# Sharing one PSUM bank of spread keys between the Vector and Scalar look-ups, and moving the point where the next batch's keys are spread

A Trainium2 kernel in raw Bass, reviewed for correctness before it was run.

## The reference

~~~python
import numpy as np
import jax
import jax.numpy as jnp
def _softmax(x, axis=-1):
    return jax.nn.softmax(x, axis=axis)
def _gelu(x):
    return jax.nn.gelu(x, approximate=True)
def _silu(x):
    return jax.nn.silu(x)
def _sigmoid(x):
    return jax.nn.sigmoid(x)
def _layernorm(x, axis=-1, eps=1e-05):
    m = jnp.mean(x, axis=axis, keepdims=True)
    v = jnp.var(x, axis=axis, keepdims=True)
    return (x - m) / jnp.sqrt(v + eps)
def _scatter_add(tgt, idx, src, axis=0):
    return tgt.at[idx].add(src)
def _segment_sum(src, seg, n):
    return jax.ops.segment_sum(src, seg, n)
kernel_name = 'mk_gnn_resnorm_d1_gnn_r8_849a8b'
def setup_inputs(seed: int=0):
    np.random.seed(seed)
    _w = jnp.asarray
    def _rec_inputs():
        import jax
        import jax.numpy as jnp
        _gk = jax.random.key(seed)
        x = -0.0005121 + 1.001 * jax.random.normal(jax.random.fold_in(_gk, 1), (12500, 32), jnp.float32)
        src = jax.random.randint(jax.random.fold_in(_gk, 2), (400000,), 0, 12500, jnp.int32)
        dst = jax.random.randint(jax.random.fold_in(_gk, 3), (400000,), 0, 12500, jnp.int32)
        _o = jnp.argsort(dst, stable=True)
        src = src[_o]
        dst = dst[_o]
        edge_attr_32 = -9.77346e-05 + 0.999888 * jax.random.normal(jax.random.fold_in(_gk, 12), (400000, 32), jnp.float32)
        return (x, src, dst, edge_attr_32)
    x, src, dst, edge_attr_32 = _rec_inputs()
    def _L0_gnn_setup():
        import jax, jax.numpy as jnp
        import numpy as np
        N_NODES = 12500
        N_EDGES = 200000
        D = 32
        key = jax.random.key(seed)
        k1, k2, k3, k4, k5 = jax.random.split(key, 5)
        node_inputs = jax.random.normal(k1, (N_NODES, D), dtype=jnp.float32)
        edge_inputs = jax.random.normal(k2, (N_EDGES, D), dtype=jnp.float32)
        src = jax.random.randint(k3, (N_EDGES,), 0, N_NODES, dtype=jnp.int32)
        dst = jax.random.randint(k4, (N_EDGES,), 0, N_NODES, dtype=jnp.int32)
        lim = 1.0 / np.sqrt(D)
        W = jax.random.uniform(k5, (D, D), minval=-lim, maxval=lim, dtype=jnp.float32)
        b = jnp.zeros((D,), dtype=jnp.float32)
        eps = jnp.zeros((1,), dtype=jnp.float32)
        return {'node_inputs': node_inputs, 'edge_inputs': edge_inputs, 'src': src, 'dst': dst, 'W': W, 'b': b, 'eps': eps}
    _L0_gnn_all = _L0_gnn_setup()
    _L0_gnn_in = {k: v for k, v in _L0_gnn_all.items() if k in ('W', 'b', 'eps')}
    del _L0_gnn_all
    return {'x': x, 'src': src, 'dst': dst, 'edge_attr_32': edge_attr_32, 'L0_gnn_W': _L0_gnn_in['W'], 'L0_gnn_b': _L0_gnn_in['b'], 'L0_gnn_eps': _L0_gnn_in['eps']}
def reference(x, src, dst, edge_attr_32, L0_gnn_W, L0_gnn_b, L0_gnn_eps):
    import jax
    import jax.numpy as jnp
    def _L0_gnn_ref(node_inputs, edge_inputs, src, dst, W, b, eps):
        import jax, jax.numpy as jnp
        import numpy as np
        N_NODES = 12500
        N_EDGES = 200000
        D = 32
        msg = jax.nn.relu(node_inputs[src] + edge_inputs)
        agg = jax.ops.segment_sum(msg, dst, num_segments=N_NODES)
        h = (1.0 + eps[0]) * node_inputs + agg
        return h @ W.T + b
    x = _layernorm(x + _L0_gnn_ref(x, edge_attr_32, src, dst, L0_gnn_W, L0_gnn_b, L0_gnn_eps), axis=-1)
    return x
_drawn_inputs = setup_inputs
def setup_inputs(seed=0):
    import zlib
    import numpy as np
    out = dict(_drawn_inputs(seed))
    spreads = {'L0_gnn_b': (0.0, 0.708)}
    factors = {}
    for name, (base, spread) in spreads.items():
        noise = np.random.default_rng([zlib.crc32(name.encode()), seed]).standard_normal(out[name].shape)
        drawn = base * np.exp(spread * noise) if base else spread * noise
        out[name] = jnp.asarray(drawn.astype(out[name].dtype))
    for name, factor in factors.items():
        out[name] = (out[name] * factor).astype(out[name].dtype)
    return out
~~~

## The kernel before

This version passed the check below.

Parts that the change does not touch are left out, as marked.

~~~python
import concourse.bass as bass
from concourse import mybir
from collections import namedtuple
from contextlib import ExitStack
Step = namedtuple("Step", "b slot use first last looks looks_on turns")
P = 128
PARTS = 3
FEATURES = 3
def gnn_kernel(nc, x, src, dst, edge, weight, bias, eps, out):
    F32, I32, BF16 = mybir.dt.float32, mybir.dt.int32, mybir.dt.bfloat16
    ALU, ACT, AX = mybir.AluOpType, mybir.ActivationFunctionType, mybir.AxisListType
    NODES, D = x.shape
    EDGES = src.shape[0]
    TILES = 23
    SHORT = EDGES // P % TILES
    BATCH, FIRST = P * TILES, P * SHORT
    BATCHES = (EDGES - FIRST) // BATCH + 1
    HALF = BATCHES // 2
    RING = 4
    PEEL = RING + 1
    LAST = (BATCHES - PEEL) % RING + RING
    ROUNDS = (BATCHES - PEEL - LAST) // RING
    ROW = TILES * D
    LOOK = 4
    POOLED = TILES - LOOK
    COLS = P * LOOK
    SIDE = P // D
    BLOCK = P * SIDE
    BLOCKS = -(-NODES // BLOCK)
    FULL = NODES // BLOCK
    REST = (NODES - FULL * BLOCK) // SIDE
    BY_ACT = 12
    BY_DVE = BLOCKS - BY_ACT
    AHEAD = 3
    WINDOW = 128
    WINDOWS = -(-NODES // WINDOW)
    PAD = (WINDOWS + 1) * WINDOW
    SUMS = PARTS * D
    MARK = 5
    MARKS = -(-TILES // MARK)
    SUM_EVERY, SIDE_AT, BACK_AT, SRC_AT = BLOCKS // MARKS, 6, 10, 22
    HIGH_AT, MID_AT, COPY_AT = 2, 7, 5
    CLEARS = 4
    MARK_AT, REST_AT, WINDOW_AT, LOW_AT = (3, 4, 6, 8, 9), 5, 7, 11
    NP = 125
    NT = NODES // NP
    TGROUP = 4
    OGROUP = 4
    ROUNDS_OUT = [(0, NT // SIDE % OGROUP)] + [(t, OGROUP) for t in range(NT % (OGROUP * SIDE), NT, OGROUP * SIDE)]
    LN_EPS = 1e-5
    ZRING = 4
    assert EDGES == FIRST + BATCH * (BATCHES - 1) and POOLED <= SHORT and PAD % CLEARS == 0 and 3 * CLEARS <= BY_ACT and BATCHES == 2 * HALF and HALF <= P
    assert NODES == NP * NT and NT % TGROUP == 0 and NT % SIDE == 0 and NT // SIDE % OGROUP > 0 and SUMS + D == P
    assert BLOCKS % MARKS == 0 and NODES % SIDE == 0
    by_act = [(i + 1) * BY_ACT // BLOCKS > i * BY_ACT // BLOCKS for i in range(BLOCKS)]
    act_blocks = [i for i in range(BLOCKS) if by_act[i]]
    dve_blocks = [i for i in range(BLOCKS) if not by_act[i]]
    src_v = src[FIRST:].rearrange("(b p j) -> b p j", p=P, j=TILES)
    src_rows = src[FIRST:].rearrange("(b e) -> b e", e=BATCH)
    dst_v = dst[FIRST:].rearrange("(b p j) -> p b j", p=P, j=TILES)
    dst_rows = dst[FIRST:].rearrange("(b e) -> b e", e=BATCH)
    edge_v = edge[FIRST:, :].rearrange("(b p j) f -> b p (j f)", p=P, j=TILES)
    src_first = src[0:FIRST].rearrange("(p j) -> p j", j=SHORT)
    dst_first = dst[0:FIRST].rearrange("(p j) -> p j", j=SHORT)
    edge_first = edge[0:FIRST, :].rearrange("(p j) f -> p (j f)", j=SHORT)
    x_v = x.rearrange("(p t) f -> p t f", t=NT)
    x_blocks = x[0:FULL * BLOCK, :].rearrange("(b p s) f -> p b (s f)", p=P, s=SIDE)
    x_rest = x[FULL * BLOCK:, :].rearrange("(p s) f -> p (s f)", s=SIDE)
    out_v = out.rearrange("(p t) f -> p t f", t=NT)
    base_dram = nc.dram_tensor("base_dram", [1, BATCHES], F32, kind="Internal").ap()
    feat_dram = nc.dram_tensor("feat_dram", [BATCHES, FEATURES, COLS], BF16, kind="Internal").ap()
    ctx = ExitStack()
    with ctx:
        def sb(name, shape, dt=F32):
            return ctx.enter_context(nc.sbuf_tensor(name, shape, dt))
        def ps(name):
            return ctx.enter_context(nc.psum_tensor(name, [P, 512], F32))
        def sem(name):
            return ctx.enter_context(nc.semaphore(name))
        index = [sb(f"index{s}", [P, TILES], I32) for s in range(RING)]
        rows = [sb(f"rows{s}", [P, ROW]) for s in range(RING)]
        msg = [sb(f"msg{s}", [P, ROW]) for s in range(RING)]
        msg_parts = [sb(f"msg_parts{s}", [P, TILES, PARTS, D], BF16) for s in range(2)]
        onehots = sb("onehots", [P, 2, TILES, WINDOW], BF16)
        onehot = [onehots[:, s, :, :] for s in range(2)]
        win = [ps(f"win{s}") for s in range(2)]
        parts = sb("parts", [P, BLOCKS, PARTS, P], BF16)
        keys = sb("keys", [P, BLOCKS])
        minus_keys = sb("minus_keys", [P, BLOCKS])
        feat = [sb(f"feat{s}", [P, COLS], BF16) for s in range(2)]
        spread = sb("spread", [P, 2, P], BF16)
        look = sb("look", [P, BLOCKS, COLS], BF16)
        side_of = sb("side_of", [P, 1])
        side_sb = sb("side_sb", [P, COLS])
        picked_sb = sb("picked_sb", [P, COLS])
        fold = sb("fold", [P, D])
        key_sb = sb("key_sb", [P, COLS])
        src_ps = ps("src_ps")
        act_ps = ps("act_ps")
        found_ps = [ps(f"found_ps{s}") for s in range(2)]
        back_ps = ps("back_ps")
        aggX = sb("aggX", [P, PAD])
        x_sb = sb("x_sb", [NP, NT, D])
        rel = sb("rel", [P, BATCHES, TILES])
        dst_sb = rel[:, :, :].bitcast(I32)
        base_all = sb("base_all", [P, BATCHES])
        base_row = sb("base_row", [1, BATCHES], I32)
        span_row = sb("span_row", [1, BATCHES])
        span_max = sb("span_max", [1, 1], I32)
        wb = sb("wb", [P, D])
        bias_row = sb("bias_row", [1, SIDE, D])
        bias_col = sb("bias_col", [P, 1])
        one_one = sb("one_one", [1, 1])
        x_stage = sb("x_stage", [P, BLOCKS, P])
        zeros = sb("zeros", [P, 1])
        dst_b = aggX[0:HALF, 0:2 * BATCH].rearrange("p (s e) -> p s e", s=2).bitcast(I32)
        src_b = look[0:HALF, :, :].rearrange("p b c -> p (b c)").bitcast(I32)[:, 0:2 * BATCH].rearrange("p (s e) -> p s e", s=2)
        hi_i, lo_i, side_i = (
            aggX[0:HALF, at:at + 2 * COLS].rearrange("p (s c) -> p s c", s=2).bitcast(I32)
            for at in range(2 * BATCH, 2 * BATCH + 3 * 2 * COLS, 2 * COLS))
        dmin = sb("dmin", [HALF, 2])
        dmax = sb("dmax", [HALF, 2])
        base_i = sb("base_i", [HALF, 2], I32)
        span = sb("span", [HALF, 2])
        feat_all = sb("feat_all", [HALF, 2, FEATURES, COLS], BF16)
        keys_i = sb("keys_i", [P, BLOCKS], I32)
        side_of_i = sb("side_of_i", [P, 1], I32)
        key_rows = sb("key_rows", [P, 1])
        iota_sb = sb("iota_sb", [P, WINDOW], I32)
        lane_i = sb("lane_i", [P, 1], I32)
        lane = sb("lane", [P, 1])
        ident = sb("ident", [P, P])
        scale = sb("scale", [P, 1])
        w_rep = sb("w_rep", [D, P])
        w_mean = sb("w_mean", [P, 1])
        ident_c = sb("ident_c", [P, D])
        bias_mean = sb("bias_mean", [1, 1])
        far = sb("far", [P, TILES])
        passes_done = sb("passes_done", [1, 1])
        lneps = sb("lneps", [NP, 1])
        iota = ps("iota")
        xT = win
        zT = win + [src_ps, iota]
        z = found_ps + [back_ps, act_ps]
        y_sb = x_sb
        var = sb("var", [NP, NT])
        rstd = sb("rstd", [NP, NT])
        zT_sb = rows
        sq = msg
        index_loaded = [sem(f"index_loaded{s}") for s in range(RING)]
        edges_loaded = [sem(f"edges_loaded{s}") for s in range(RING)]
        rows_gathered = [sem(f"rows_gathered{s}") for s in range(RING)]
        first_gathered = sem("first_gathered")
        gathers_started = sem("gathers_started")
        sums_ready = sem("sums_ready")
        sums_step = sem("sums_step")
        high_ready = sem("high_ready")
        rest_ready = sem("rest_ready")
        mid_ready = sem("mid_ready")
        msgs_ready = sem("msgs_ready")
        onehot_ready = sem("onehot_ready")
        win_ready = sem("win_ready")
        win_added = sem("win_added")
        feat_loaded = [sem(f"feat_loaded{s}") for s in range(2)]
        src_ready = sem("src_ready")
        keys_ready = sem("keys_ready")
        keys_copied = sem("keys_copied")
        side_ready = sem("side_ready")
        squared = sem("squared")
        look_act_ready = sem("look_act_ready")
        look_dve_ready = sem("look_dve_ready")
        look_used = sem("look_used")
        side_copied = sem("side_copied")
        picked = sem("picked")
        back_ready = sem("back_ready")
        dst_loaded = sem("dst_loaded")
        src_loaded = sem("src_loaded")
        x_loaded = sem("x_loaded")
        zeros_ready = sem("zeros_ready")
        aggX_cleared = sem("aggX_cleared")
        stage_cleared = sem("stage_cleared")
        bias_ready = sem("bias_ready")
        stage_loaded = sem("stage_loaded")
        weights_loaded = sem("weights_loaded")
        small_loaded = sem("small_loaded")
        spread_ready = sem("spread_ready")
        parts_ready = sem("parts_ready")
        feat_ready = sem("feat_ready")
        feat_written = sem("feat_written")
        bases_ready = sem("bases_ready")
        base_written = sem("base_written")
        base_rows_loaded = sem("base_rows_loaded")
        base_all_loaded = sem("base_all_loaded")
        iota_ready = sem("iota_ready")
        ident_ready = sem("ident_ready")
        setup_step = sem("setup_step")
        w_ready = sem("w_ready")
        wb_ready = sem("wb_ready")
        xT_ready = sem("xT_ready")
        x_copied = sem("x_copied")
        span_ready = sem("span_ready")
        agg_ready = sem("agg_ready")
        zT_ready = sem("zT_ready")
        zT_copied = sem("zT_copied")
        z_ready = sem("z_ready")
        sq_ready = sem("sq_ready")
        var_ready = sem("var_ready")
        std_ready = sem("std_ready")
        rstd_ready = sem("rstd_ready")
        out_ready = sem("out_ready")
        out_stored = sem("out_stored")
        far_loaded = sem("far_loaded")
# ... lines 213 to 268 left out
        def _(sp):
# ... lines 270 to 278 left out
            sp.wait_ge(feat_written, 16)
            sp.dma_start(feat[0][0:FEATURES, :], feat_of(0)).then_inc(feat_loaded[0], 16)
            def load(s):
                if not s.first:
# ... lines 283 to 289 left out
                if s.looks and not (s.first and s.slot == 0):
                    wait_count(sp, side_ready, s.b - 1)
                    sp.dma_start(feat[s.slot % 2][0:FEATURES, :], feat_of(s.b)).then_inc(feat_loaded[s.slot % 2], 16)
            def spread_bases():
                sp.wait_ge(bases_ready, 1)
# ... lines 295 to 321 left out
        def _(pool):
            nc.gpsimd.iota(iota_sb[:, :], pattern=[[1, WINDOW]], base=0, channel_multiplier=0).then_inc(iota_ready, 1)
            nc.gpsimd.iota(keys_i[:, :], pattern=[[P, BLOCKS]], base=0, channel_multiplier=1).then_inc(iota_ready, 1)
            nc.gpsimd.iota(lane_i[:, :], pattern=[[0, 1]], base=0, channel_multiplier=1).then_inc(iota_ready, 1)
            def gather_tiles(slot, tiles, done):
# ... lines 327 to 349 left out
        def _(dve):
# ... lines 351 to 356 left out
            nc.vector.memset(x_stage[:, FULL, :], 0.0).then_inc(stage_cleared, 1)
            nc.vector.memset(feat[0][:, :].bitcast(F32), 0.0)
            nc.vector.memset(feat[1][:, :].bitcast(F32), 0.0)
            nc.vector.memset(lneps[:, :], LN_EPS)
            nc.vector.memset(one_one[:, :], 1.0)
# ... lines 362 to 384 left out
            own(nc.vector.scalar_tensor_tensor(key_rows[:, :], ident[:, 0:1], float(P), ident[:, 1:2], ALU.mult, ALU.add))
            nc.vector.tensor_copy(spread[:, 0, :], key_rows[:, :].to_broadcast([P, P]))
            nc.vector.tensor_copy(spread[:, 1, :], ident[:, 2:3].to_broadcast([P, P])).then_inc(spread_ready, 1)
            dve.wait_ge(small_loaded, 32)
            nc.vector.tensor_scalar(scale[:, :], scale[:, :], 1.0, None, ALU.add)
# ... lines 390 to 393 left out
            dve.wait_ge(w_ready, 2)
            nc.vector.tensor_copy(bias_col[:, :], back_ps[:, D:D + 1])
            own(nc.vector.tensor_reduce(w_mean[:, :], back_ps[:, 0:D], AX.X, ALU.add))
            own(nc.vector.tensor_scalar(w_mean[:, :], w_mean[:, :], 1.0 / D, None, ALU.mult))
            own(nc.vector.tensor_scalar(wb[:, :], back_ps[:, 0:D], w_mean[:, 0:1], None, ALU.subtract))
            nc.vector.scalar_tensor_tensor(wb[SUMS:P, :], wb[SUMS:P, :], scale[SUMS:P, 0:1], ident_c[SUMS:P, :],
                                           ALU.mult, ALU.add).then_inc(wb_ready, 1)
# ... lines 401 to 414 left out
            def place_edges():
# ... lines 416 to 421 left out
                nc.vector.tensor_reduce(span_max[0:1, 0:1], span_row[0:1, :], AX.X, ALU.max).then_inc(span_ready, 1)
            def mark(slot2, which, tiles):
                shape = [P, tiles.stop - tiles.start, WINDOW]
                return nc.vector.tensor_tensor(
                    onehot[slot2][:, tiles, :], iota[:, 0:WINDOW].rearrange("p (o w) -> p o w", o=1).to_broadcast(shape),
                    which.to_broadcast(shape), ALU.is_equal)
            def mark_batch(b, slot, part):
                slot2, n = slot % 2, tiles_of(b)
                if part == 0:
                    wait_count(dve, win_ready, b - 1)
                tiles = slice(part * MARK, min((part + 1) * MARK, n))
                if tiles.start >= n:
                    return
                which = rel[:, bass.ds(row_of(b), 1), tiles].rearrange("p o j -> p (o j)").rearrange("p (j o) -> p j o", o=1)
                done = mark(slot2, which, tiles)
                if tiles.stop == n:
                    done.then_inc(onehot_ready, 1)
            def add_window(b, slot):
                base = dve.value_load(base_row[0:1, bass.ds(row_of(b), 1)], min_val=0, max_val=NODES - 1)
                dve.wait_ge(win_ready, b + 1)
                if isinstance(b, int) and b == 0:
                    dve.wait_ge(aggX_cleared, CLEARS)
                wait_count(dve, win_added, b)
                at = aggX[0:SUMS, bass.ds(base, WINDOW)]
                nc.vector.tensor_tensor(at, at, win[slot % 2][0:SUMS, 0:WINDOW], ALU.add).then_inc(win_added, 1)
            def add_rows(s):
                dve.wait_ge(rows_gathered[s.slot], s.use * (16 * POOLED) + 16 * POOLED)
                dve.wait_ge(edges_loaded[s.slot], s.use * 16 + 16)
                to, of = msg[s.slot], rows[s.slot]
                if s.first and s.slot == 0:
                    dve.wait_ge(first_gathered, 16 * (SHORT - POOLED))
                    all_of = slice(0, SHORT * D)
                    nc.vector.tensor_tensor(to[:, all_of], of[:, all_of], to[:, all_of], ALU.add).then_inc(sums_ready, 1)
                else:
                    got, looked_up = slice(0, POOLED * D), slice(POOLED * D, ROW)
                    nc.vector.tensor_tensor(to[:, got], of[:, got], to[:, got], ALU.add).then_inc(sums_step, 1)
                    dve.wait_ge(back_ready, s.b)
                    dve.wait_ge(sums_step, s.b)
                    nc.vector.tensor_tensor(to[:, looked_up], back_ps[:, 0:LOOK * D], to[:, looked_up], ALU.add).then_inc(sums_ready, 1)
            def rest(slot, n, done):
                nc.vector.scalar_tensor_tensor(messages(slot, n), messages(slot, n), 0.0, parts_of(slot, n, 0),
                                               ALU.max, ALU.subtract).then_inc(done, 1)
            def rest_of(b, slot):
                dve.wait_ge(high_ready, b + 1)
                rest(slot, tiles_of(b), rest_ready)
            def low(slot, n, done):
                nc.vector.tensor_tensor(parts_of(slot, n, 2), messages(slot, n), parts_of(slot, n, 1), ALU.subtract).then_inc(done, 1)
            def low_of(b, slot):
                dve.wait_ge(mid_ready, b + 1)
                low(slot, tiles_of(b), msgs_ready)
            def look_up(k, i):
                bl = dve_blocks[i]
                dve.wait_ge(src_ready, k + 1)
                wait_count(dve, look_used, (k - 1) * BLOCKS + bl + 1)
                nc.vector.tensor_scalar(look[:, bl, :], src_ps[:, :], keys[:, bl:bl + 1], None,
                                        ALU.is_equal).then_inc(look_dve_ready, 1)
            def pick(s):
                dve.wait_ge(side_copied, s.b + 1)
                dve.wait_ge(look_used, s.b * BLOCKS + BLOCKS)
                wait_count(dve, back_ready, s.b)
                nc.vector.scalar_tensor_tensor(picked_sb[:, :], side_sb[:, :], side_of[:, 0:1], found_ps[s.slot % 2][:, :],
                                               ALU.is_equal, ALU.mult).then_inc(picked, 1)
            def batch(s):
                if s.first and s.slot == 0:
                    add_rows(s)
                    for i in range(AHEAD):
                        look_up(0, i)
                if s.looks:
                    for i in range(AHEAD, BY_DVE):
                        look_up(s.b, i)
                        if reaches(s, 1):
                            if i in MARK_AT:
                                mark_batch(s.b - 1, s.slot - 1, MARK_AT.index(i))
                            if i == REST_AT:
                                rest_of(s.b - 1, (s.slot - 1) % RING)
                            if i == LOW_AT:
                                low_of(s.b - 1, (s.slot - 1) % RING)
                        if i == WINDOW_AT and reaches(s, 3):
                            add_window(s.b - 3, s.slot - 3)
                    if s.first and s.slot == 0:
                        find_bases()
                    if s.looks_on:
                        for i in range(AHEAD):
                            look_up(s.b + 1, i)
                    else:
                        for part in range(MARKS):
                            mark_batch(s.b, s.slot, part)
                    pick(s)
                    if s.first and s.slot == 0:
                        place_edges()
                    else:
                        add_rows(s)
                else:
                    add_window(s.b - 3, s.slot - 3)
                    rest_of(s.b - 1, (s.slot - 1) % RING)
                    for part in range(MARKS):
                        mark_batch(s.b, s.slot, part)
                    low_of(s.b - 1, (s.slot - 1) % RING)
                    add_window(s.b - 2, s.slot - 2)
# ... lines 521 to 565 left out
                if k >= 1:
                    t0, per = ROUNDS_OUT[k - 1]
                    t = slice(t0, t0 + per * SIDE)
                    dve.wait_ge(std_ready, k)
                    nc.vector.reciprocal(rstd[:, t], rstd[:, t]).then_inc(rstd_ready, 1)
                    dve.wait_ge(rstd_ready, k)
                    nc.vector.tensor_tensor(
                        y_sb[:, t, :].rearrange("p (r i) f -> p i r f", i=per), z_round(z_of(k - 1), per),
                        rstd[:, t].rearrange("p (i r o) -> p i r o", i=per, o=1).to_broadcast([NP, per, SIDE, D]),
                        ALU.mult).then_inc(out_ready, 1)
        @block.scalar
        def _(act):
            act.dma_start(x_sb[:, :, :], x_v).then_inc(x_loaded, 16)
            load_rows(act, dst_b, dst, dst_rows, dst_loaded)
            for r in range(P // D):
                act.dma_start(w_rep[:, r * D:(r + 1) * D], weight).then_inc(weights_loaded, 16)
            act.dma_start(scale[:, :], eps.rearrange("(a b) -> a b", a=1).to_broadcast([P, 1])).then_inc(small_loaded, 16)
            act.dma_start(bias_row[:, :, :], bias.rearrange("(a o f) -> a o f", a=1, o=1).to_broadcast([1, SIDE, D])).then_inc(small_loaded, 16)
            act.dma_start(dst_sb[:, 0:BATCHES - 1, :], dst_v).then_inc(base_all_loaded, 16)
            act.dma_start(dst_sb[:, BATCHES - 1, 0:SHORT], dst_first).then_inc(base_all_loaded, 16)
            for g in range(NT // TGROUP):
                act.wait_ge(xT_ready, g + 1)
                nc.scalar.copy(aggX_v[SUMS:P, g * TGROUP:(g + 1) * TGROUP, :], xT_group(g)).then_inc(x_copied, 1)
            def clear_sums(part):
                if part == 0:
                    act.wait_ge(zeros_ready, 1)
                    act.wait_ge(bases_ready, 1)
                n = PAD // CLEARS
                nc.scalar.copy(aggX[0:SUMS, part * n:(part + 1) * n], zeros[0:SUMS, :].to_broadcast([SUMS, n])).then_inc(aggX_cleared, 1)
            def high_of(b, slot):
                act.wait_ge(sums_ready, b + 1)
                wait_count(act, win_ready, b - 1)
                nc.scalar.activation(parts_of(slot, tiles_of(b), 0), messages(slot, tiles_of(b)), ACT.Relu).then_inc(high_ready, 1)
            def mid_of(b, slot):
                act.wait_ge(rest_ready, b + 1)
                nc.scalar.copy(parts_of(slot, tiles_of(b), 1), messages(slot, tiles_of(b))).then_inc(mid_ready, 1)
            def square(s, i):
                bl = act_blocks[i]
                wait_count(act, look_used, (s.b - 1) * BLOCKS + bl + 1)
                nc.scalar.activation(look[:, bl, :], key_sb[:, :], ACT.Square, bias=minus_keys[:, bl:bl + 1]).then_inc(squared, 1)
            def mark(s, i):
                bl = act_blocks[i]
                act.wait_ge(squared, s.b * BY_ACT + i + 1)
                nc.scalar.activation(look[:, bl, :], look[:, bl, :], ACT.Relu, scale=-2.0, bias=1.0).then_inc(look_act_ready, 1)
            def batch(s):
                if s.looks:
                    act.wait_ge(keys_ready, s.b + 1)
                    nc.scalar.copy(key_sb[:, :], act_ps[:, :]).then_inc(keys_copied, 1)
                    act.wait_ge(keys_copied, s.b + 1)
                    square(s, 0)
                    for i in range(BY_ACT):
                        if i + 1 < BY_ACT:
                            square(s, i + 1)
                        mark(s, i)
                        if s.first and s.slot == 1 and i % 3 == 1 and i // 3 < CLEARS:
                            clear_sums(i // 3)
                        if i == HIGH_AT and reaches(s, 1):
                            high_of(s.b - 1, (s.slot - 1) % RING)
                        if i == MID_AT and reaches(s, 1):
                            mid_of(s.b - 1, (s.slot - 1) % RING)
                        if i == COPY_AT:
                            act.wait_ge(side_ready, s.b + 1)
                            wait_count(act, picked, s.b)
                            nc.scalar.copy(side_sb[:, :], act_ps[:, :]).then_inc(side_copied, 1)
                else:
                    high_of(s.b - 1, (s.slot - 1) % RING)
                    mid_of(s.b - 1, (s.slot - 1) % RING)
                    nc.scalar.activation(rstd[:, 0:1], lneps[:, :], ACT.Sqrt)
                    high_of(s.b, s.slot)
                    mid_of(s.b, s.slot)
            batches(act, batch)
            act.wait_ge(span_ready, 1)
            reach = act.value_load(span_max[0:1, 0:1], min_val=0, max_val=NODES)
            with act.If(reach >= WINDOW):
                def split_far(b, n):
                    act.wait_ge(far_sums, b + 1)
                    nc.scalar.activation(parts_of(0, n, 0), messages(0, n), ACT.Relu).then_inc(far_high, 1)
                    act.wait_ge(far_rest, b + 1)
                    nc.scalar.copy(parts_of(0, n, 1), messages(0, n)).then_inc(far_mid, 1)
                split_far(0, SHORT)
                with act.Fori(0, BATCHES - 1) as row:
                    split_far(row + 1, TILES)
            rounds = len(ROUNDS_OUT)
            for k in range(rounds + 2):
                if k < rounds:
                    cols = ROUNDS_OUT[k][1] * NP
                    act.wait_ge(zT_ready, k + 1)
                    if k >= ZRING:
                        act.wait_ge(z_ready, k - ZRING + 1)
                    nc.scalar.activation(zT_sb[k % ZRING][:, 0:cols], zT[k % ZRING][:, 0:cols], ACT.Identity, bias=bias_col[:, 0:1]).then_inc(zT_copied, 1)
                if 1 <= k <= rounds:
                    act.wait_ge(z_ready, k)
                    if k > ZRING:
                        act.wait_ge(var_ready, k - ZRING)
                    nc.scalar.activation(sq_of(k - 1), z_of(k - 1), ACT.Square).then_inc(sq_ready, 1)
                if k >= 2:
                    t0, per = ROUNDS_OUT[k - 2]
                    t = slice(t0, t0 + per * SIDE)
                    act.wait_ge(var_ready, k - 1)
                    nc.scalar.activation(rstd[:, t], var[:, t], ACT.Sqrt, bias=lneps[:, 0:1], scale=1.0 / D).then_inc(std_ready, 1)
        @block.tensor
        def _(pe):
            pe.wait_ge(ident_ready, 1)
            pe.wait_ge(weights_loaded, 16 * (P // D))
            nc.tensor.matmul(back_ps[:, 0:D], w_rep[:, :], ident[0:D, 0:D], start=True, stop=True).then_inc(w_ready, 1)
            pe.wait_ge(bias_ready, 1)
            nc.tensor.matmul(back_ps[:, D:D + 1], bias_row[:, :, :].rearrange("o r f -> o (r f)"), one_one[:, :], start=True, stop=True).then_inc(w_ready, 1)
            pe.wait_ge(x_loaded, 16)
            for g in range(NT // TGROUP):
                if g >= 2:
                    pe.wait_ge(x_copied, g - 1)
                for t in range(TGROUP):
                    last = nc.tensor.transpose(xT[g % 2][0:D, t * NP:(t + 1) * NP], x_sb[:, g * TGROUP + t, :],
                                               ident[0:NP, 0:NP])
                last.then_inc(xT_ready, 1)
            def sum_tiles(slot2, tiles, n):
                for j in tiles:
                    last = nc.tensor.matmul(win[slot2][0:SUMS, 0:WINDOW], msg_parts[slot2][:, j, :, :].rearrange("p n f -> p (n f)"),
                                            onehot[slot2][:, j, :], start=(j == 0), stop=(j == n - 1))
                return last
            def sum_batch(b, slot, part):
                if part == 0:
                    wait_count(pe, win_added, b - 1)
                    pe.wait_ge(onehot_ready, b + 1)
                    pe.wait_ge(msgs_ready, b + 1)
                n = tiles_of(b)
                tiles = range(part * MARK, min((part + 1) * MARK, n))
                if tiles.start >= n:
                    return
                last = sum_tiles(slot % 2, tiles, n)
                if tiles.stop == n:
                    last.then_inc(win_ready, 1)
            def turn_back(s):
                pe.wait_ge(picked, s.b)
                pe.wait_ge(sums_ready, s.b)
                picked_v = picked_sb[:, :].rearrange("r (p j) -> r j p", j=LOOK)
                for j in range(LOOK):
                    last = nc.tensor.matmul(back_ps[:, j * D:(j + 1) * D], picked_v[:, j, :], fold[:, :], start=True, stop=True)
                last.then_inc(back_ready, 1)
            def spread_keys(k, slot2, turns):
                pe.wait_ge(feat_loaded[slot2], turns * 16 + 16)
                wait_count(pe, look_dve_ready, k * BY_DVE)
                nc.tensor.matmul(src_ps[:, :], spread[:, 0, :], feat[slot2][:, :], start=True, stop=True).then_inc(src_ready, 1)
                wait_count(pe, side_copied, k)
                nc.tensor.matmul(act_ps[:, :], spread[:, 0, :], feat[slot2][:, :], start=True, stop=True).then_inc(keys_ready, 1)
            def look_up(s):
                a = d = 0
                for bl in range(BLOCKS):
                    if bl % SUM_EVERY == 0 and reaches(s, 2):
                        sum_batch(s.b - 2, (s.slot - 2) % RING, bl // SUM_EVERY)
                    if bl == BACK_AT and reaches(s, 1):
                        turn_back(s)
                    if bl == SIDE_AT:
                        pe.wait_ge(keys_copied, s.b + 1)
                        nc.tensor.matmul(act_ps[:, :], spread[:, 1, :], feat[s.slot % 2][:, :], start=True, stop=True).then_inc(side_ready, 1)
                    if bl == SRC_AT and s.looks_on:
                        spread_keys(s.b + 1, (s.slot + 1) % 2, s.turns + s.slot % 2)
                    if bl == 0:
                        wait_count(pe, picked, s.b - 1)
                    if by_act[bl]:
                        a += 1
                        pe.wait_ge(look_act_ready, s.b * BY_ACT + a)
                    else:
                        d += 1
                        pe.wait_ge(look_dve_ready, s.b * BY_DVE + d)
                    for n in range(PARTS):
                        last = nc.tensor.matmul(found_ps[s.slot % 2][:, :], parts[:, bl, n, :], look[:, bl, :],
                                                start=(bl == 0 and n == 0), stop=(bl == BLOCKS - 1 and n == PARTS - 1))
                    last.then_inc(look_used, 1)
            def batch(s):
                if s.first and s.slot == 0:
                    pe.wait_ge(spread_ready, 1)
                    spread_keys(0, 0, 0)
                    pe.wait_ge(parts_ready, 1)
                    pe.wait_ge(wb_ready, 1)
                    pe.wait_ge(x_copied, NT // TGROUP)
                if s.looks:
                    look_up(s)
                else:
                    turn_back(s)
                    for b in range(BATCHES - 3, BATCHES):
                        for part in range(MARKS):
                            sum_batch(b, b % RING, part)
            batches(pe, batch)
            pe.wait_ge(span_ready, 1)
            reach = pe.value_load(span_max[0:1, 0:1], min_val=0, max_val=NODES)
            with pe.If(reach >= WINDOW):
                def sum_far(b, n):
                    with pe.Fori(0, WINDOWS) as w:
                        pe.wait_ge(far_msgs, b + 1)
                        pe.wait_ge(far_added, b * WINDOWS + w + 1)
                        pe.wait_ge(far_onehot, b * WINDOWS + w + 1)
                        sum_tiles(0, range(n), n).then_inc(far_win, 1)
                sum_far(0, SHORT)
                with pe.Fori(0, BATCHES - 1) as row:
                    sum_far(row + 1, TILES)
            pe.wait_ge(agg_ready, 1)
            for k in range(len(ROUNDS_OUT) + 1):
                if k < len(ROUNDS_OUT):
                    t0, per = ROUNDS_OUT[k]
                    if k >= ZRING:
                        pe.wait_ge(zT_copied, k - ZRING + 1)
                    for r in range(SIDE):
                        last = nc.tensor.matmul(zT[k % ZRING][r * D:(r + 1) * D, 0:per * NP], wb[:, :],
                                                aggX_v[:, t0 + r * per:t0 + (r + 1) * per, :], start=True, stop=True)
                    last.then_inc(zT_ready, 1)
                if k >= 1:
# ... lines 773 to 776 left out
                    for i in range(per):
                        last = nc.tensor.transpose(z[(k - 1) % ZRING][0:NP, i * P:(i + 1) * P], zT_sb[(k - 1) % ZRING][:, i * NP:(i + 1) * NP], ident[:, :])
                    last.then_inc(z_ready, 1)
def kernel(x, src, dst, edge_attr_32, L0_gnn_W, L0_gnn_b, L0_gnn_eps):
# ... lines 781 to 787 left out
    args = [nc.dram_tensor(n, a.shape, mb.dt.from_np(a.dtype), kind="ExternalInput").ap() for n, a in arrays.items()]
    out = nc.dram_tensor("out", list(x.shape), mb.dt.float32, kind="ExternalOutput").ap()
# ... lines 790 to 793 left out
~~~

## The change

Each look-up batch used to spread the same source keys into PSUM twice, once into `src_ps` for VectorE and once into `act_ps` for ScalarE. The new version spreads them once into `src_ps`. ScalarE copies that bank to `key_sb`, and VectorE starts its compares once the copy is done, so the two engines never read the bank together. The other bank becomes `side_ps` and holds only the side values, which removes one matmul per batch and the `keys_ready` semaphore. The spread for the next batch also starts earlier, at block 20 instead of 22.

~~~diff
--- before.py
+++ after.py
@@ -37,9 +37,9 @@
     PAD = (WINDOWS + 1) * WINDOW
     SUMS = PARTS * D
     MARK = 5
     MARKS = -(-TILES // MARK)
-    SUM_EVERY, SIDE_AT, BACK_AT, SRC_AT = BLOCKS // MARKS, 6, 10, 22
+    SUM_EVERY, SIDE_AT, BACK_AT, SRC_AT = BLOCKS // MARKS, 6, 10, 20
     HIGH_AT, MID_AT, COPY_AT = 2, 7, 5
     CLEARS = 4
     MARK_AT, REST_AT, WINDOW_AT, LOW_AT = (3, 4, 6, 8, 9), 5, 7, 11
     NP = 125
@@ -93,11 +93,11 @@
         side_of = sb("side_of", [P, 1])
         side_sb = sb("side_sb", [P, COLS])
         picked_sb = sb("picked_sb", [P, COLS])
         fold = sb("fold", [P, D])
+        src_ps = ps("src_ps")
         key_sb = sb("key_sb", [P, COLS])
-        src_ps = ps("src_ps")
-        act_ps = ps("act_ps")
+        side_ps = ps("side_ps")
         found_ps = [ps(f"found_ps{s}") for s in range(2)]
         back_ps = ps("back_ps")
         aggX = sb("aggX", [P, PAD])
         x_sb = sb("x_sb", [NP, NT, D])
@@ -140,9 +140,9 @@
         lneps = sb("lneps", [NP, 1])
         iota = ps("iota")
         xT = win
         zT = win + [src_ps, iota]
-        z = found_ps + [back_ps, act_ps]
+        z = found_ps + [back_ps, side_ps]
         y_sb = x_sb
         var = sb("var", [NP, NT])
         rstd = sb("rstd", [NP, NT])
         zT_sb = rows
@@ -162,9 +162,8 @@
         win_ready = sem("win_ready")
         win_added = sem("win_added")
         feat_loaded = [sem(f"feat_loaded{s}") for s in range(2)]
         src_ready = sem("src_ready")
-        keys_ready = sem("keys_ready")
         keys_copied = sem("keys_copied")
         side_ready = sem("side_ready")
         squared = sem("squared")
         look_act_ready = sem("look_act_ready")
@@ -470,9 +469,9 @@
                 dve.wait_ge(mid_ready, b + 1)
                 low(slot, tiles_of(b), msgs_ready)
             def look_up(k, i):
                 bl = dve_blocks[i]
-                dve.wait_ge(src_ready, k + 1)
+                dve.wait_ge(keys_copied, k + 1)
                 wait_count(dve, look_used, (k - 1) * BLOCKS + bl + 1)
                 nc.vector.tensor_scalar(look[:, bl, :], src_ps[:, :], keys[:, bl:bl + 1], None,
                                         ALU.is_equal).then_inc(look_dve_ready, 1)
             def pick(s):
@@ -608,10 +607,10 @@
                 act.wait_ge(squared, s.b * BY_ACT + i + 1)
                 nc.scalar.activation(look[:, bl, :], look[:, bl, :], ACT.Relu, scale=-2.0, bias=1.0).then_inc(look_act_ready, 1)
             def batch(s):
                 if s.looks:
-                    act.wait_ge(keys_ready, s.b + 1)
-                    nc.scalar.copy(key_sb[:, :], act_ps[:, :]).then_inc(keys_copied, 1)
+                    act.wait_ge(src_ready, s.b + 1)
+                    nc.scalar.copy(key_sb[:, :], src_ps[:, :]).then_inc(keys_copied, 1)
                     act.wait_ge(keys_copied, s.b + 1)
                     square(s, 0)
                     for i in range(BY_ACT):
                         if i + 1 < BY_ACT:
@@ -625,9 +624,9 @@
                             mid_of(s.b - 1, (s.slot - 1) % RING)
                         if i == COPY_AT:
                             act.wait_ge(side_ready, s.b + 1)
                             wait_count(act, picked, s.b)
-                            nc.scalar.copy(side_sb[:, :], act_ps[:, :]).then_inc(side_copied, 1)
+                            nc.scalar.copy(side_sb[:, :], side_ps[:, :]).then_inc(side_copied, 1)
                 else:
                     high_of(s.b - 1, (s.slot - 1) % RING)
                     mid_of(s.b - 1, (s.slot - 1) % RING)
                     nc.scalar.activation(rstd[:, 0:1], lneps[:, :], ACT.Sqrt)
@@ -704,21 +703,20 @@
                 last.then_inc(back_ready, 1)
             def spread_keys(k, slot2, turns):
                 pe.wait_ge(feat_loaded[slot2], turns * 16 + 16)
                 wait_count(pe, look_dve_ready, k * BY_DVE)
+                wait_count(pe, keys_copied, k)
                 nc.tensor.matmul(src_ps[:, :], spread[:, 0, :], feat[slot2][:, :], start=True, stop=True).then_inc(src_ready, 1)
-                wait_count(pe, side_copied, k)
-                nc.tensor.matmul(act_ps[:, :], spread[:, 0, :], feat[slot2][:, :], start=True, stop=True).then_inc(keys_ready, 1)
             def look_up(s):
                 a = d = 0
                 for bl in range(BLOCKS):
                     if bl % SUM_EVERY == 0 and reaches(s, 2):
                         sum_batch(s.b - 2, (s.slot - 2) % RING, bl // SUM_EVERY)
                     if bl == BACK_AT and reaches(s, 1):
                         turn_back(s)
                     if bl == SIDE_AT:
-                        pe.wait_ge(keys_copied, s.b + 1)
-                        nc.tensor.matmul(act_ps[:, :], spread[:, 1, :], feat[s.slot % 2][:, :], start=True, stop=True).then_inc(side_ready, 1)
+                        wait_count(pe, side_copied, s.b)
+                        nc.tensor.matmul(side_ps[:, :], spread[:, 1, :], feat[s.slot % 2][:, :], start=True, stop=True).then_inc(side_ready, 1)
                     if bl == SRC_AT and s.looks_on:
                         spread_keys(s.b + 1, (s.slot + 1) % 2, s.turns + s.slot % 2)
                     if bl == 0:
                         wait_count(pe, picked, s.b - 1)
~~~

## The check

The check is the build for the chip, then a run in the instruction-level simulator with its race detector on. The run must end, and the outputs must be finite and agree with the reference within bounds. The ways it can end:

A. it passes
B. a data race: two accesses to the same memory (SBUF, PSUM or DRAM) that nothing orders, a PSUM bank conflict among them
C. a semaphore race: a wait that different increments can meet, or an increment or clear that is not ordered with a wait and can change what the wait sees
D. deadlock or hang: instructions wait on each other for ever, whether the build finds the cycle, the simulator stops, or the run times out
E. NaN or inf turns up in an output or on the way
F. wrong values: finite, but they differ from the reference by more than the check allows
G. a read of memory that was never written or still holds another tile's data, or an access out of bounds
H. the build refuses the kernel: no space, an operand or instruction that the hardware rules do not allow, or a check of the builder such as low-precision accumulation
I. the chip stops the program with an error

## The review, before the run

Constants used below: `BATCHES` = 136, `BLOCKS` = 25, `BY_ACT` = 12, `BY_DVE` = 13. ACT blocks are 2, 4, …, 24 and DVE blocks are 0, 1, 3, 5, …, 23. `SUM_EVERY` = 5.

**`src_ps`.** PE writes it in `spread_keys(k)`. ACT reads it once per batch after `act.wait_ge(src_ready, s.b + 1)`. DVE reads it 13 times after `dve.wait_ge(keys_copied, k + 1)`.
- By the Trainium skill's PSUM page, two engines reading one bank and quadrant at once is already a collision. The `keys_copied` wait puts every DVE read after ACT's only read, so no overlap remains.
- The overwrite for batch b+1 waits for `look_dve_ready` at (b+1)·13 and `keys_copied` at b+1.
- DVE issues batch b's remaining ten look-ups before the three ahead for b+1. The count (b+1)·13 is therefore met by exactly batch b's reads.

**`side_ps`.** PE writes at `SIDE_AT` after `wait_count(pe, side_copied, s.b)`, and ACT reads after `side_ready` reaches s.b+1. Batch b's write therefore follows ACT's read of batch b-1. The old `keys_copied` wait there protected keys in the shared bank, and keys no longer go there.

**`feat`.** SP reloads a slot after `side_ready` reaches s.b-1, which is the side matmul of batch s.b-2. That matmul follows the key matmul of its batch on PE. PE has by then also waited for block 0's look-up, which waits for `keys_copied`, which waits for `src_ready`.

**Deadlock, the riskiest area.** DVE's look-ahead for b+1 now needs ACT to have entered batch b+1, so ACT must be able to finish batch b without anything DVE does later.
- ACT's batch b needs `sums_ready` ≥ b and `picked` ≥ b, both from DVE's batch b-1.
- It needs `rest_ready` ≥ b, which DVE supplies at i = 5, before the look-ahead.
- It needs `side_ready` from PE at block 6, and `look_used` values from batch b-1.
- None of these waits on `pick(b)` or `add_rows(b)`, which follow the look-ahead. `pick(b)` waits for all 25 blocks anyway.

**`SRC_AT` = 20.** PE now waits before block 20 for all 13 DVE look-ups of batch b, up to block 23.
- Those need only `look_used` from batch b-1 and ACT's `keys_copied` at b+1.
- The work interleaved with them needs `win_ready` ≥ b-2 (met in PE's batch b-1), `high_ready` and `mid_ready`.
- `mid_of` sits at ACT's i = 7, after the side copy at i = 5, which needs PE's block 6 and `picked` ≥ b from DVE's batch b-1. `low_of` at DVE's i = 11 therefore does not depend on block 20.
- `sum_batch` part 4 also falls on block 20, but stands before the spread in program order.
- The b+1 feature load waits for batch b-1's side matmul, well before this point.

**Start.** `spread_keys(0)` precedes PE's waits for `parts_ready`, `wb_ready` and `x_copied`. ACT reaches its first copy after the xT copies, and PE issues those transposes earlier. DVE's first look-ups therefore get `keys_copied` = 1. For batch 1, ACT copies the keys before `clear_sums`, and `find_bases` precedes the look-ahead, so `bases_ready` closes no cycle. ACT's first write into `look`, which overlays `src_b`, still follows the feature load through `src_ready`.

**End.** There are 135 look-up batches, and the last has `looks_on` false, so no extra spread is issued. The tail reuses `src_ps` in `zT` and `side_ps` in `z`. PE waits for `agg_ready`; DVE has by then waited for `keys_copied` (`look_up`) and `side_copied` (`pick`), so ACT's reads are ordered before the reuse.

**Other points.**
- `key_sb` is written and read only by ACT. `mark` waits for the last square before the next copy.
- Eight PSUM banks are allocated, as before: two `win`, `src_ps`, `side_ps`, two `found_ps`, `back_ps`, `iota`.
- Both old banks came from the same matmul operands, so the values are identical.
- `src_ready`, `keys_copied` and `side_copied` each have a single incrementing engine.

The least trusted place is the new chain PE spread, ACT copy, DVE look-ahead, together with the earlier PE wait. Traced through, it has no back edge. A leftover `act_ps` or `keys_ready` in an omitted line would stop the build, but the ACT code and nearly all of the PE code are visible and hold none.

A 0.92, B 0.02, C 0.01, D 0.025, E 0.003, F 0.007, G 0.003, H 0.01, I 0.002.

Forecast: A.

## The result

The version passed the check.

## Why

The change holds because each of the two banks has one writer, and every new reader or writer waits on a count that the previous user has already raised. No run with a part left out is shown, so the "would break" cases below are reasoning, not run.

**Two readers of `src_ps`.** ScalarE reads the bank once per look-up batch and raises `keys_copied` in `nc.scalar.copy(key_sb[:, :], src_ps[:, :]).then_inc(keys_copied, 1)`. VectorE starts each compare with `dve.wait_ge(keys_copied, k + 1)`, so its 13 reads come after that copy. Had the old wait on `src_ready` stayed, both engines could have read the bank together. The Trainium skill's PSUM page counts two reads by different engines in one bank and quadrant as a collision.

**Overwriting `src_ps`.** `spread_keys(b + 1)` waits for `look_dve_ready` at (b+1)·13. VectorE cannot reach that count with look-ahead work, because its look-ups for b+1 need `keys_copied` at b+2, which needs this very spread. The added `wait_count(pe, keys_copied, k)` is already implied: the counted look-ups waited for `keys_copied` at b+1 themselves. Written with `k + 1` it would hang, since PE would wait for the copy of keys it had not yet produced.

**`side_ps`.** PE writes batch b's side values after `wait_count(pe, side_copied, s.b)`, that is, after ScalarE's copy for batch b-1. A count of `s.b + 1` there would also hang, because ScalarE's copy for batch b waits in `act.wait_ge(side_ready, s.b + 1)` for this matmul.

**The longer chain.** VectorE's three look-ups ahead now need ScalarE to finish batch b and enter batch b+1. Apart from the `zeros_ready` and `bases_ready` waits of `clear_sums` in batch 1, whose raising lines are not printed, ScalarE's batch b waits directly on VectorE only for `sums_ready` at b, `picked` at b and `rest_ready` at b. The first two come from earlier batches, and the third comes at `REST_AT` = 5, before the look-ahead. A wait in ScalarE's batch b on `pick(b)` would have closed a cycle.

**`SRC_AT` = 20.** At block 20 PE waits for VectorE's look-up 12 (block 23). In code order that follows `low_of` at 11, which waits for `mid_ready`. ScalarE raises `mid_ready` at step 7, after its side copy at step 5, which needs PE's block 6. PE has passed block 6 by then. With `SRC_AT` from 0 to 5, PE would stop in batch 1, the first with a `low_of`, before issuing the side matmul, VectorE would stop in `low_of`, ScalarE would stop at the side copy, and nothing would move.

**Reuse at the end.** `zT` takes `src_ps` and `z` takes `side_ps`. PE's own last `turn_back` waits `pe.wait_ge(picked, s.b)` with s.b = 135, so `pick(134)` is done, and that waited for `side_copied` at 135. PE also consumed all 135·13 VectorE look-ups, each of which waited for its key copy.

**Values.** The removed matmul had the same operands, `spread[:, 0, :]` and the same `feat` slot, so ScalarE's keys keep their values. The bank count stays at eight.

The pass does not settle whether the version is faster, whether every wait is needed, or whether the `reach >= WINDOW` branch was entered. The definitions of `wait_count` and `batches` are not printed.

## On a chip

The pass covers the modelled order of accesses, not the chip's timing, and no chip run is shown. The Trainium skill's PSUM page says two engines in one bank and quadrant at once raise an error, and on `src_ps` in the look-up batches the `src_ready`, `keys_copied` and `look_dve_ready` waits in the code are what keep that from happening. Whether waiting for ScalarE's copy costs VectorE more than the saved matmul gains is open.

## The review in hindsight

The forecast was right. The deciding step was listing what ScalarE's batch b needs from VectorE and checking that each item comes before the look-ahead: "None of these waits on `pick(b)` or `add_rows(b)`, which follow the look-ahead." The count argument for `look_dve_ready` at (b+1)·13 was also sound, since the three look-ups ahead cannot be mixed into it.

One argument was weaker than it needed to be. For the reuse of the banks at the end, the review said "PE waits for `agg_ready`; DVE has by then waited for `keys_copied` (`look_up`) and `side_copied` (`pick`)". The instruction that raises `agg_ready` is not printed, so that step assumed VectorE raises it. PE's own `pe.wait_ge(picked, s.b)` in the last `turn_back`, and its waits on `look_dve_ready`, prove the same order from printed lines.

The review cleared `SRC_AT` = 20 but gave no limit. The limit follows from the lines it quoted: the spread must not stand before the side matmul at `SIDE_AT` = 6.

## What to carry to other kernels

When two engines come to share one PSUM bank, check that the second reader waits for the first reader's completion and not only for the writer, because two reads can collide as well. Then check that the next write waits for both readers, and that the awaited count cannot be made up by look-ahead work. When a wait is moved to another engine's semaphore or earlier in a loop, list everything that engine needs in the same trip, directly or through a third engine, and confirm that each item stands earlier in the code order of the engine that supplies it.
